# A change to a kernel

A Trainium2 kernel in raw Bass. Each change is traced through the code before it is run; then its result is given, and at the end why.

## The inputs

From the reference program:

~~~python
kernel_name = 'mk_sandwich_d1_jaxref_r8_07be8e'
~~~

The reference program's inputs, by name, type and shape:

~~~text
L0_attn_hidden_states: float32 [8, 512, 128]
L0_attn_Wq: float32 [256, 128]
L0_attn_Wk: float32 [256, 128]
L0_attn_Wv: float32 [1024, 128]
L0_attn_Wo: float32 [128, 1024]
L0_attn_g_weight: float32 [64]
L0_ffn_Wqkv: float32 [6, 128, 3072]
L0_ffn_q_scale: float32 [6, 64]
L0_ffn_k_scale: float32 [6, 64]
L0_ffn_Wo: float32 [6, 1024, 128]
L0_ffn_ln_g: float32 [6, 128]
L0_ffn_ln_b: float32 [6, 128]
L0_ffn_W1: float32 [6, 128, 682]
L0_ffn_b1: float32 [6, 682]
L0_ffn_W2: float32 [6, 341, 128]
L0_ffn_b2: float32 [6, 128]
~~~

## The kernel

This version passes the check below. Parts that the changes do not touch are left out, as marked.

~~~python
from contextlib import ExitStack
import numpy as np
import concourse.bass as bass
from concourse import mybir
F32 = mybir.dt.float32
F32R = mybir.dt.float32r
BF16 = mybir.dt.bfloat16
ACT = mybir.ActivationFunctionType
ALU = mybir.AluOpType
AX_X = mybir.AxisListType.X
NB, L, D = 8, 512, 128
DEPTH = 6
F1 = 341
FP = [(0, 114), (114, 114), (228, 113)]
# ... lines 15 to 24 stand in the diff
    CONST_COLS += _w
KEPT = CONST["bsel"][0]
STAGED = {n: CONST[n][0] - KEPT for n in ("bsel", "own", "next", "last", "mask")}
def constants():
    c = np.zeros((128, CONST_COLS), np.float32)
    def part(n):
        o, w = CONST[n]
        return c[:, o:o + w]
    eye = np.eye(128, dtype=np.float32)
    part("ident")[:] = eye
    part("cm")[:] = eye - np.float32(1.0 / 128)
    part("om")[:] = 1.0 / 128
    r = np.arange(128)
    part("tri")[:] = r[:, None] <= r[None, :]
    for k in range(2):
# ... lines 40 to 48 stand in the diff
    for i in range(8):
        for s in range(2):
            for base in (0, 16):
                part("bsel")[32 * (i % 4) + 2 * (i // 4) + s + base, 128 * i + 64 * s:128 * i + 64 * s + 64] = 1.0
            part("tsel")[64 * s:64 * s + 64, 32 * i + 4 * (i // 2) + 2 * s + i % 2] = 1.0
    part("down")[:] = r[:, None] + 32 == r[None, :]
    part("wrap")[:] = r[:, None] - 96 == r[None, :]
# ... lines 56 to 65 left out
    part("mask")[:] = np.tile(m, (1, 8))
# ... lines 67 to 72 left out
    scale = base[None, :] ** power[:, None]
# ... lines 74 to 77 left out
    tabs = [dims(cos * scale) * 8.0, dims(sin * scale) * sgn * 8.0, dims(cos / scale), dims(sin / scale) * sgn]
    for i, a in enumerate(tabs):
        part("tab")[:, 512 * i:512 * i + 512] = np.concatenate([a.T, a.T], 0)
    return c
# ... lines 82 to 88 stand in the diff
        self.line.append((stage, key))
        for i, (at, by, of, last) in enumerate(banks):
            if at is None:
                at = self.ring.pop(0)
                self.ring.append(at)
            self.hold(at, stage, key, i)
            self.busy[at] = (by, of * (n - 1) + last)
        return n
# ... lines 97 to 105 stand in the diff
        return self.rank[stage, key]
def turns(*gens):
    gens = list(gens)
    while gens:
# ... lines 110 to 120 stand in the diff
            next(g)
        except StopIteration:
            return False
    return True
def norm_stages(o, kind, b):
    o.put("N1", kind, b, banks=[(None, "n1_act", 2, 2)])
    yield
    o.put("N2", kind, b, banks=[(None, "n2_dve", 1, 1)])
    yield
    o.put("N3", kind, b)
    yield
    rel = {"in": "in_dve", "mid": "mid_dve", "x": "xa_dve", "end": "end_dve"}[kind]
    per = 2 if kind == "x" else 1
    o.put("N4", kind, b, banks=[(None, rel, 1, 1)])
# ... lines 135 to 210 stand in the diff
        o.ring.append(at)
        o.hold(at, st, (i,), 0)
        o.busy[at] = (by, value)
        o.put(st, i)
    def fill(u, k):
        if not 0 <= u < NB * DEPTH:
# ... lines 217 to 241 left out
    for n in range(-8, NS + 9):
        u, k, m, p = n // 8, n % 8, n // 2, n // 2 - 1
        even = n % 2 == 0
        scores, values = 0 <= m < NS // 2, 0 <= p < NS // 2
# ... lines 246 to 302 left out
def build(nc, xin, cst, awq, awk, awv, awo, wqkv, wo, w1, w2, vec, out):
    o = order()
    no = o.no
    with ExitStack() as ctx:
        def sb(name, shape, dt=F32, c=ctx):
            return c.enter_context(nc.sbuf_tensor(name, shape, dt))
        x1d = nc.dram_tensor("x1_scratch", (128, NB, L), F32, kind="Internal").ap()
        rootd = nc.dram_tensor("root_scratch", (2, 16, L), F32, kind="Internal").ap()
        sumd = nc.dram_tensor("sum_scratch", (2, 2, 2, L), F32, kind="Internal").ap()
        PS = ctx.enter_context(nc.psum_tensor("PS", [128, 8, 512], F32))
        bank = [PS[:, i, :] for i in range(8)]
        X = sb("X", [128, NB, L + 1])
        C = sb("C", [128, KEPT])
        VEC = sb("VEC", [128, DEPTH, 16])
# ... lines 317 to 321 left out
        N = [sb(f"N{i}", [128, 4, 4]) for i in range(3)]
        with ExitStack() as ca:
            WH = sb("WH", [128, 3072], F32R, ca)
# ... lines 325 to 340 stand in the diff
        W2 = [sb(f"W2{i}", [128, 3, 128]) for i in range(2)]
        BI = [sb(f"BI{i}", [128, 8]) for i in range(2)]
        Q = sb("Q", [128, 8, L])
# ... lines 344 to 346 left out
        TPB = sb("TPB", [128, 5, 2, L])
        TR = [sb(f"TR{i}", [128, 2, L]) for i in range(2)]
        TP = [TPB[:, i, :, :] for i in range(4)]
# ... lines 350 to 355 left out
        RS = [sb(f"RS{i}", [128, 2, L]) for i in range(2)]
        NV = sb("NV", [128, 3, 128])
        RB = [sb(f"RB{i}", [128, 2, L]) for i in range(2)]
# ... lines 359 to 367 stand in the diff
        ident, cmt = cn("ident"), cn("cm")
        class Sems(dict):
            def __missing__(self, n):
                self[n] = ctx.enter_context(nc.semaphore(n))
                return self[n]
        sem = Sems()
        class Waits:
            def __init__(self, e):
                self.e, self.seen = e, {}
            def wait_ge(self, name, value):
                if self.seen.get(name, 0) < value:
                    self.seen[name] = value
# ... lines 380 to 387 stand in the diff
            return TP[2 + b % 2][:, 0, :] if kind == "end" else T[{"in": 3, "mid": 4, "x": 5}[kind]][:, :]
        def nsq(kind, b):
            return SX[b % 2] if kind == "end" else SQ[0]
        def free(on, stage, key, i=0):
            f = o.free[stage, key, i]
            if f:
                on.wait_ge(f[0], f[1])
# ... lines 395 to 399 left out
        def sync_program(e):
            on = Waits(e)
            e.dma_start(C[:, :], cst[:, 0:KEPT]).then_inc(sem["c_in"], 16)
            e.dma_start(VEC[:, :, :], vec).then_inc(sem["vec_in"], 16)
# ... lines 404 to 407 left out
            e.dma_start(AOf[:, 2048:3072], awv).then_inc(sem["awv_in"], 16)
            e.dma_start(WOA[:, :, :], awo.rearrange("p (c d) -> p c d", c=8)).then_inc(sem["awo_in"], 16)
            for st, key in o.line:
                if st == "AL":
                    b, = key
                    if b:
                        on.wait_ge("al_pe", b)
                    e.dma_start(T[2][:, :].rearrange("p (a d) -> p a d", a=4),
                                xin[b].rearrange("(a p) d -> p a d", p=128)).then_inc(sem["x_in"], 16)
# ... lines 417 to 423 stand in the diff
                    if b > 1:
                        on.wait_ge("e3_pe", b - 1)
                    else:
                        on.wait_ge("ad_pool", o.count["AD"])
                    e.dma_start(TP[b % 2][:, 1, :], x1d[:, b, :]).then_inc(sem[f"x1_in{b % 2}"], 16)
                elif st == "E3":
                    b, = key
                    on.wait_ge("e3_act", b + 1)
                    e.dma_start(out[b].rearrange("(a p) d -> p a d", p=128),
                                TP[b % 2][:, 0, :].rearrange("p (a d) -> p a d", a=4)).then_inc(sem[f"y_out{b}"], 16)
# ... lines 434 to 448 left out
                elif st == "RB":
                    n, = key
                    q, at = n // 4, 4 * (n % 4)
# ... lines 452 to 473 left out
            for b in range(NB):
                on.wait_ge(f"y_out{b}", 16)
                on.wait_ge(f"x1_out{b}", 16)
        def tensor_program(e):
            on = Waits(e)
            def mm(dst, lhsT, rhs, start=True, stop=True, **kw):
                return e.matmul(dst, lhsT, rhs, start=start, stop=stop, **kw)
            def mm3(dst, lh, ll, rh, rl):
                mm(dst, lh, rh, True, False)
                mm(dst, lh, rl, False, False)
                return mm(dst, ll, rh, False, True)
# ... lines 485 to 488 left out
            for st, key in o.line:
                if st == "AL":
# ... lines 491 to 493 left out
                    free(on, st, key)
                    for i in range(4):
                        p = e.transpose(bk(st, key)[:, 128 * i:128 * i + 128], T[2][:, 128 * i:128 * i + 128], ident)
# ... lines 497 to 503 stand in the diff
                        on.wait_ge("ao_act", b + 1)
                    elif kind == "x":
                        on.wait_ge("az_pool", b + 1)
                    else:
                        on.wait_ge("e1_act", 2 * no("E1", b))
                    free(on, st, key)
                    mm(bk(st, key)[:, :], cmt, src[:, 0:L]).then_inc(sem["n1_pe"], 1)
                elif st == "N2":
                    kind, b = key
                    on.wait_ge("n1_act", 2 * no("N1", *key) - 1)
                    free(on, st, key)
                    g = bk(st, key)
                    for k in range(4):
                        p = mm(g[:, k:k + 1], nsq(kind, b)[:, 128 * k:128 * k + 128], cn("om"))
                    p.then_inc(sem["n2_pe"], 1)
                elif st == "N4":
                    on.wait_ge("n3_dve", 3 * no("N3", *key))
                    free(on, st, key)
# ... lines 522 to 581 stand in the diff
                elif st == "AM":
                    b, hp = key
# ... lines 584 to 599 stand in the diff
                    free(on, st, key)
                    for i in range(4):
                        p = e.transpose(bk(st, key)[:, 128 * i:128 * i + 128], TP[b % 2][:, 1, 128 * i:128 * i + 128], ident)
                    p.then_inc(sem["e3_pe"], 1)
                elif st == "WB":
# ... lines 605 to 608 left out
                    for i in range(6):
                        at = F1 * (i // 3) + FP[i % 3][0]
# ... lines 611 to 621 left out
                elif st == "SS":
# ... lines 623 to 627 left out
                    for c in range(4):
                        p = mm(nb[32 * c:32 * c + 32, 0:128], sel, SX[i % 3][:, 128 * c:128 * c + 128], i % 8 == 0, i % 8 == 7,
                               skip_group_check=True)
                    p.then_inc(sem["ss_pe"], 1)
                elif st == "VP":
                    j, = key
                    u, hf, c = j // 8, j // 4 % 2, j % 4
# ... lines 635 to 640 left out
                elif st == "S1":
# ... lines 642 to 647 left out
                    for hp in range(2 * m % 8, 2 * m % 8 + 2):
                        for c in range(4):
                            for r in range(4):
                                j = 4 * c + r
                                nq = min(64, L - 32 * j)
                                at = 256 * (hp % 2) + 64 * c
# ... lines 654 to 675 left out
                elif st == "SU":
# ... lines 677 to 680 left out
                    for sel, prev, c0 in (("own4", 0, 0), ("next4", 1, 0), ("last4", 1, 1)):
                        for t in range(4):
                            at = 512 * (t % 2) + 256 * (t // 2)
                            pt = PP[m % 2][:, at:at + 256].rearrange("p (c u a) -> p c u a", u=2, a=32)
                            p = mm(g[32 * t:32 * t + 32, c0:4, :], cn(sel), pt[:, 0:4 - c0, prev, :], not prev, c0 == 1,
                                   skip_group_check=True)
                    p.then_inc(sem["su_pe"], 1)
                elif st == "PV":
# ... lines 689 to 697 left out
                    for c in range(4):
                        for x in range(2):
                            for s in range(2):
# ... lines 701 to 704 left out
                                at = 512 * s + 256 * x + 64 * c
# ... lines 706 to 736 left out
                elif st in ("F4g", "F4a"):
                    u, i = key[0] // 3, key[0] % 3
                    l, b = lb(u)
                    at, n = FP[i]
# ... lines 741 to 745 left out
                    mm(bk(st, key)[0:n, :], W1[l % 2][:, at:at + n], XC[:, :]).then_inc(sem["f4_pe"], 1)
# ... lines 747 to 755 left out
        def vector_program(e):
            on = Waits(e)
            def rsqrt(nt, at, n, name, r):
                v, x, u, w = (nt[:, i, at:at + n] for i in range(4))
                on.wait_ge(name + "_act", 2 * r)
                e.tensor_tensor(u, v, x, ALU.mult).then_inc(sem[name + "_dve"], 1)
                on.wait_ge(name + "_dve", 3 * r - 2)
                e.scalar_tensor_tensor(u, u, -0.5, x, ALU.mult, ALU.mult).then_inc(sem[name + "_dve"], 1)
                on.wait_ge(name + "_dve", 3 * r - 1)
                e.scalar_tensor_tensor(w, u, 1.5, x, ALU.add, ALU.mult).then_inc(sem[name + "_dve"], 1)
# ... lines 766 to 773 stand in the diff
                e.tensor_tensor(u[:, :], v[:, :], x[:, :], ALU.mult).then_inc(sem[name + "_dve"], 1)
                on.wait_ge(name + "_dve", 3 * r - 2)
                e.scalar_tensor_tensor(u[:, :], u[:, :], -0.5, x[:, :], ALU.mult, ALU.mult).then_inc(sem[name + "_dve"], 1)
                on.wait_ge(name + "_dve", 3 * r - 1)
                e.scalar_tensor_tensor(x[:, :], u[:, :], 1.5, x[:, :], ALU.add, ALU.mult).then_inc(sem[name + "_dve"], 1)
# ... lines 779 to 782 left out
            e.tensor_copy(identb[:, :], ident).then_inc(sem["cc_dve"], 1)
            for n in range(6):
                src = AOf[:, 512 * n:512 * n + 512]
                c = slice(512 * n, 512 * n + 512)
                on.wait_ge("aw_act", n + 1)
                e.tensor_tensor(WL[:, c], src, WH[:, c].bitcast(F32), ALU.subtract).then_inc(sem["aw_dve"], 1)
            tb = CONST["tab"][0]
            for st, key in o.line:
                if st == "N2":
                    kind, b = key
                    r = no(st, *key)
                    on.wait_ge("n2_pe", r)
                    if kind != "end" and b:
                        on.wait_ge("n4_pe", no("N4", kind, b - 1))
                    elif kind == "end" and b > 1:
                        on.wait_ge("n4_pe", no("N4", kind, b - 2))
                    e.tensor_scalar(nbuf(*key)[:, 0, 0:4], bk(st, key)[:, 0:4], EPS, None, ALU.add).then_inc(sem["n2_dve"], 1)
                elif st == "N3":
                    rsqrt(nbuf(*key), 0, 4, "n3", no(st, *key))
                elif st == "AX":
                    b, = key
# ... lines 804 to 840 stand in the diff
                        on.wait_ge("ai2_dve", 3 * b)
                    on.wait_ge("ar_pe", 2 * b + 2)
                    e.tensor_scalar(T[10][:, :], ssb[:, :], 1.0 / 64, 4 * EPS, ALU.mult, ALU.add).then_inc(sem["ai1_dve"], 1)
                elif st == "AI2":
                    root(T[10], T[11], T[12], "ai2", no(st, *key))
                elif st == "AI3":
                    two_parts(T[12], T[13], key, st, "ai3")
                elif st == "AM":
# ... lines 849 to 855 stand in the diff
                    on.wait_ge("n1_act", 2 * no("N1", "mid", b))
                    on.wait_ge("n4_pe", no("N4", "mid", b))
                    e.tensor_tensor(T[6][:, :], T[4][:, :], bk("N4", ("mid", b))[:, :], ALU.mult).then_inc(sem["mid_dve"], 1)
                elif st == "AW":
                    b, = key
                    g = bk("N4", ("x", b))
                    on.wait_ge("zero_pool", 4)
                    on.wait_ge("n1_act", 2 * no("N1", "x", b))
                    on.wait_ge("n4_pe", no("N4", "x", b))
                    e.tensor_tensor(X[0:64, b, 0:L], T[5][0:64, :], g[0:64, :], ALU.mult).then_inc(sem["xa_dve"], 1)
                    e.tensor_tensor(X[64:128, b, 1:1 + L], T[5][64:128, :], g[64:128, :], ALU.mult).then_inc(sem["xa_dve"], 1)
                elif st == "E2":
                    b, = key
                    xc = TP[2 + b % 2][:, 0, :]
                    on.wait_ge("n1_act", 2 * no("N1", "end", b))
                    on.wait_ge("n4_pe", no("N4", "end", b))
                    e.tensor_tensor(xc, xc, bk("N4", ("end", b))[:, :], ALU.mult).then_inc(sem["end_dve"], 1)
                elif st == "WB":
                    l, = key
                    on.wait_ge("wb_pe", l + 1)
                    e.tensor_tensor(BI[l % 2][0:114, 0:6], bk(st, key)[0:114, 0:6], VEC[0:114, l, 2:8], ALU.add).then_inc(sem["wb_dve"], 1)
                elif st == "PJ":
                    i, = key
                    l, n, w = i // 128, i // 2, i % 2
                    at = CONST["tab"][0] + 1024 * w
# ... lines 881 to 937 left out
                elif st == "WO":
# ... lines 939 to 941 left out
                    x0, x1 = X[0:64, b, 0:L], X[64:128, b, 1:1 + L]
# ... lines 943 to 972 left out
                elif st == "F5":
# ... lines 974 to 976 left out
                    x0, x1 = X[0:64, b, 0:L], X[64:128, b, 1:1 + L]
# ... lines 978 to 980 left out
        def scalar_program(e):
# ... lines 982 to 989 left out
            for n in range(6):
                if n < 4:
                    on.wait_ge("rep_pool", 3 * (n // 2) + 3)
                    src = AOf[:, 512 * n:512 * n + 512]
                else:
                    on.wait_ge("awv_in", 16)
                    src = AOf[:, 512 * n:512 * n + 512]
                e.copy(WH[:, 512 * n:512 * n + 512], src).then_inc(sem["aw_act"], 1)
            for st, key in o.line:
                if st == "LD":
                    l, = key
                    if l == 0:
                        on.wait_ge("xa_dve", 16)
                        for b in range(NB):
                            on.wait_ge(f"x1_out{b}", 16)
# ... lines 1005 to 1012 left out
                    e.dma_start(WO[l % 2][:, :, :], wo[l].rearrange("(c p) d -> p c d", p=128)).then_inc(sem["wo_in"], 16)
                    for i, (at, n) in enumerate(FP):
# ... lines 1015 to 1025 stand in the diff
                    if kind == "end" and b < 2:
                        on.wait_ge("ss_pe", o.count["SS"])
                    elif r > 1:
                        on.wait_ge("n2_pe", r - 1 if kind != "end" else no("N2", "end", b - 2))
                    on.wait_ge("n1_pe", r)
# ... lines 1031 to 1036 stand in the diff
                        on.wait_ge("xa_dve", 2 * b)
                    elif kind == "end" and b > 1:
                        on.wait_ge("e2_pool", b - 1)
                    e.copy(nxc(kind, b), bk(st, key)[:, :]).then_inc(sem["n1_act"], 1)
                elif st == "N3":
                    r = no(st, *key)
                    nt = nbuf(*key)
                    on.wait_ge("n2_dve", no("N2", *key))
# ... lines 1045 to 1054 stand in the diff
                        on.wait_ge("aq_dve", r - 3)
                    on.wait_ge("aq_pe", r)
                    e.copy(T[7 + r % 3][:, :].bitcast(F32R), bk(st, key)[:, :]).then_inc(sem["aq_act"], 1)
# ... lines 1058 to 1086 stand in the diff
                        on.wait_ge("ai3_dve", b)
                    on.wait_ge("ai1_dve", b + 1)
                    ln_exp(T[11][:, :], T[10][:, :], T[12][:, :], -0.5, "ai1_act", b + 1)
                elif st == "AI3":
# ... lines 1091 to 1102 stand in the diff
                    if b > 1:
                        on.wait_ge(f"y_out{b - 2}", 16)
                    else:
                        on.wait_ge("ad_pool", o.count["AD"])
                    on.wait_ge("f5_dve", 2 * (NB * (DEPTH - 1) + b) + 2)
                    e.copy(u[0:64, :], X[0:64, b, 0:L]).then_inc(sem["e1_act"], 1)
                    e.copy(u[64:128, :], X[64:128, b, 1:1 + L]).then_inc(sem["e1_act"], 1)
                elif st == "E3":
                    b, = key
                    on.wait_ge("e3_pe", b + 1)
                    e.copy(TP[b % 2][:, 0, :], bk(st, key)[:, :]).then_inc(sem["e3_act"], 1)
                elif st == "TB":
                    table("natural_log_exp_and_others" if key[1] else "gelu_and_others")
                elif st == "PJ":
# ... lines 1117 to 1120 left out
                    e.activation(SX[i % 3][:, :], bk(st, key)[:, :], ACT.Square).then_inc(sem["pj_act"], 1)
# ... lines 1122 to 1127 left out
                elif st == "VP":
                    j, = key
                    u, hf, c = j // 8, j // 4 % 2, j % 4
# ... lines 1131 to 1134 left out
                elif st == "S3":
# ... lines 1136 to 1140 left out
                    e.activation(PP[m % 2][:, :].rearrange("p (s c) -> p s c", s=2), PS[:, 0:2, :], ACT.Exp).then_inc(sem["s3_act"], 1)
                elif st == "F1":
# ... lines 1143 to 1147 left out
                    e.activation(H[0][:, :], bk(st, key)[:, :], ACT.Square).then_inc(sem["f1_act"], 1)
                    e.copy(XC[:, :], bk(st, key)[:, :]).then_inc(sem["f1_act"], 1)
# ... lines 1150 to 1153 left out
                elif st == "F4g":
                    u, i = key[0] // 3, key[0] % 3
                    l, n = u // NB, FP[i][1]
                    if u:
                        on.wait_ge("f5_pe", u)
                    on.wait_ge("wb_dve", l + 1)
                    on.wait_ge("f4_pe", 2 * key[0] + 1)
# ... lines 1161 to 1171 stand in the diff
                src = Vf[:, 3072 + 256 * n:3328 + 256 * n].rearrange("p (h c) -> p h c", c=16)
                on.wait_ge(name, 16)
                for i in range(3):
                    e.tensor_copy(dst[:, :, 16 * i:16 * i + 16], src).then_inc(sem["rep_pool"], 1)
# ... lines 1176 to 1188 stand in the diff
                    on.wait_ge(f"x1_in{b % 2}", 16 * (b // 2) + 16)
                    on.wait_ge("end_dve", b + 1)
                    e.tensor_tensor(r, r, TP[2 + b % 2][:, 0, :], ALU.add).then_inc(sem["e2_pool"], 1)
                elif st == "WB":
                    l, = key
                    on.wait_ge("wb_pe", l + 1)
                    e.tensor_scalar(W1[l % 2][:, 0:2 * F1], W1[l % 2][:, 0:2 * F1], VEC[:, l, 0:1], None, ALU.mult).then_inc(sem["wb_pool"], 1)
                elif st == "LD" and key[0] == 0:
                    on.wait_ge("xa_dve", 16)
                    for b in range(NB):
                        on.wait_ge(f"x1_out{b}", 16)
# ... lines 1200 to 1203 left out
                elif st == "PR":
# ... lines 1205 to 1208 left out
                    e.tensor_tensor(dst, dst, RB[i // 2 % 2][:, i % 2, :], ALU.mult).then_inc(sem["pr_pool"], 1)
# ... lines 1210 to 1242 left out
def kernel(**inputs):
# ... lines 1244 to 1272 left out
    for name, a in data:
        a = _np.ascontiguousarray(a)
        arrays["in_" + name] = a
        args.append(nc.dram_tensor("in_" + name, a.shape, _mybir.dt.from_np(a.dtype), kind="ExternalInput").ap())
# ... lines 1277 to 1280 left out
~~~

## The check

Each version is built for the chip and then run in the instruction-level simulator with its race detector on. The run must end, and the outputs must be finite and agree with the reference within bounds. A version can fail by a data race, a semaphore race, a deadlock, NaN or inf, wrong values, a read of memory that it has not written, or a refusal by the build. The simulator fills memory that was never written with NaN and refuses most reads of bytes that still belong to an earlier tile. The race detector takes semaphore waits and drains, with what follows from them, as order. Queue order serves between TensorE's matmuls and transposes, except in the row-tile case below; on another engine it does not order a compute instruction's write after an earlier compute instruction's read, whatever the distance. It also counts as data races, when nothing orders them, two engines on one PSUM bank and 32-partition quadrant, reads included; two matmuls from different row tiles of one tiling mode into one bank and quadrant; and two Pool instructions in which different Q7 cores both read or both write the same 16 partitions, the cores being counted from each operand's start partition. A wait on an engine's compute instruction covers its earlier compute instructions. Most reads of SBUF or PSUM bytes last written under another tensor's name are refused, padding included.

## Change 1, to the kernel above

~~~diff
--- before.py
+++ after.py
@@ -15,10 +15,11 @@
 EPS = 1e-5
 NEG = -1.0e30
 NS = 8 * NB * DEPTH
+PARTS = [(0,), (1,), (2, 3)]
 TWIN = np.arange(64) // 2 + 32 * (np.arange(64) % 2)
 CONST = {}
 CONST_COLS = 0
-for _n, _w in (("ident", 128), ("cm", 128), ("om", 1), ("tri", 128), ("hsel", 64), ("cum", 12), ("hilo", 3), ("tsel", 256),
+for _n, _w in (("ident", 128), ("cm", 128), ("om", 1), ("tri", 128), ("hsel", 64), ("hilo", 3), ("tsel", 256),
                ("down", 128), ("wrap", 128), ("id32", 32), ("own4", 32), ("next4", 32), ("last4", 32), ("tab", 2048),
                ("bsel", 1024), ("own", 128), ("next", 128), ("last", 128), ("mask", 512)):
     CONST[_n] = (CONST_COLS, _w)
@@ -40,9 +41,6 @@
         for base in (0, 16):
             for s in range(2):
                 part("hsel")[64 * s:64 * s + 64, 32 * k + base + 2 * k + s] = 1.0
-    for j in range(3):
-        for i in range(4):
-            part("cum")[:, 4 * j + i] = float(i > j)
     part("hilo")[:, 0] = -1.0 * (r % 64 // 16 == 1)
     part("hilo")[:, 1] = -1.0 * (r % 64 // 16 == 2)
     part("hilo")[:, 2] = -1.0 * (r % 32 >= 16)
@@ -82,7 +80,7 @@
 class Order:
     def __init__(self):
         self.line, self.rank, self.count, self.bank, self.free = [], {}, {}, {}, {}
-        self.ring, self.xs, self.rr, self.busy = [0, 1], ["x0", "x1"], ["r0", "r1"], {}
+        self.ring, self.busy = [], {}
     def put(self, stage, *key, banks=()):
         n = self.count.get(stage, 0) + 1
         self.count[stage] = self.rank[stage, key] = n
@@ -97,9 +95,6 @@
     def hold(self, at, stage, key, i):
         self.bank[stage, key, i] = at
         self.free[stage, key, i] = self.busy.get(at)
-    def turn(self, ring, stage, *key):
-        ring.append(ring.pop(0))
-        self.hold(ring[-1], stage, key, 0)
     def keep(self, at, by, value):
         self.busy[at] = (by, value)
     def no(self, stage, *key):
@@ -110,11 +105,6 @@
         for g in list(gens):
             if not ahead(g):
                 gens.remove(g)
-def until(g):
-    for mark in g:
-        if mark:
-            return
-        yield
 def ahead(g, n=1):
     for _ in range(n):
         try:
@@ -135,76 +125,56 @@
     o.keep(o.bank["N4", (kind, b), 0], rel, per * (b + 1))
 def order():
     o = Order()
-    o.ring = [0, 1, 7]
-    def a_load(b):
-        o.put("AL", b, banks=[(None, "al_act", 1, 1)])
-        yield
-        yield from norm_stages(o, "in", b)
-        o.put("AX", b)
-        o.turn(o.xs, "AX", b)
-        yield
-    def a_qk(b, hf):
-        for hp in range(4 * hf, 4 * hf + 4):
+    o.ring = [6, 7]
+    def norm(kind, b):
+        rel, per = {"in": ("in_dve", 1), "mid": ("mid_dve", 1), "x": ("xa_dve", 2)}[kind]
+        return [lambda: o.put("N1", kind, b, banks=[(None, "n1_act", 2, 2)]),
+                lambda: (o.put("N2", kind, b, banks=[(None, "n2_dve", 1, 1)]), o.put("N3", kind, b)),
+                lambda: (o.put("N4", kind, b, banks=[(None, rel, 1, 1)]), o.keep(o.bank["N4", (kind, b), 0], rel, per * (b + 1)))]
+    def batch(b):
+        at = {}
+        def do(t, f, *a, **kw):
+            at.setdefault(24 * b + t, []).append(lambda: f(*a, **kw))
+        do(-36, o.put, "AL", b, banks=[(None, "al_act", 1, 1)])
+        for t, f in zip((-34, -32, -30), norm("in", b)):
+            do(t, f)
+        do(-30, o.put, "AX", b)
+        do(-27, o.put, "AC", b, banks=[(None, "ac_dve", 1, 1)])
+        for hp in range(8):
             for n in range(2):
-                o.put("AQ", b, hp, n, banks=[(None, "aq_dve", 1, 1)])
-                yield
-    def a_v(b):
-        for i in range(4):
-            for n in range(2):
-                o.put("AV", b, i, n, banks=[(None, "av_act", 1, 1)])
-            yield
-        o.keep(o.bank["AX", (b,), 0], "av_pe", 8 * (b + 1))
-        o.put("AC", b, banks=[(None, "ac_dve", 1, 1)])
-        yield
-    def a_attend(b):
+                do(3 * hp - 9 + n, o.put, "AQ", b, hp, n, banks=[(None, "aq_dve", 1, 1)])
+        for n in range(2):
+            for i in range(4):
+                do((-10, 2)[n] + 3 * i, o.put, "AV", b, i, n, banks=[(None, "av_act", 1, 1)])
+        do(13, o.put, "AR", b, 0)
+        do(25, o.put, "AR", b, 1)
+        do(25, o.put, "AI1", b)
+        do(26, o.put, "AI2", b)
+        do(28, o.put, "AI3", b)
         for hp in range(8):
-            for j in range(4):
-                o.put("AS", b, hp, j)
-                yield
-                o.put("AY", b, hp, j)
-            o.put("AE", b, hp)
-            yield
-            if hp % 4 == 3:
-                o.put("AR", b, hp // 4)
-            if hp == 3:
-                yield True
-        o.put("AI1", b)
-        yield
-        o.put("AI2", b)
-        yield
-        o.put("AI3", b)
-        o.turn(o.rr, "AI3", b)
-        yield
-        for hp in range(8):
-            o.put("AM", b, hp, banks=[(None, "am_dve", 1, 1)])
-            if hp % 2:
-                yield
-        o.keep(o.bank["AI3", (b,), 0], "am_pe", 8 * (b + 1))
-    def a_out(b):
-        o.put("AO", b, banks=[(None, "ao_act", 1, 1)])
-        yield
-        yield from norm_stages(o, "mid", b)
-        o.put("AZ", b)
-        yield
-        yield from norm_stages(o, "x", b)
-        o.put("AW", b)
-        yield
-    def a_next(b):
-        yield from a_load(b)
-        yield from a_qk(b, 0)
-    turns(a_next(0))
-    turns(a_v(0))
-    for b in range(NB):
-        att = a_attend(b)
-        gens = []
-        if b:
-            gens = [a_out(b - 1)]
-            ahead(gens[0], 1)
-        turns(until(att), a_qk(b, 1), *gens)
-        turns(att, *([a_next(b + 1)] if b + 1 < NB else []))
-        if b + 1 < NB:
-            turns(a_v(b + 1))
-    turns(a_out(NB - 1))
+            do(29 + hp // 2, o.put, "AM", b, hp, banks=[(None, "am_dve", 1, 1)])
+            do(31 + hp // 2, o.put, "AO", b, hp)
+        mid, x = norm("mid", b), norm("x", b)
+        do(36, mid[0])
+        do(38, mid[1])
+        do(40, mid[2])
+        do(40, o.put, "AZ", b)
+        do(43, x[0])
+        do(45, x[1])
+        do(47, x[2])
+        do(47, o.put, "AW", b)
+        return at
+    plans = [batch(b) for b in range(NB)]
+    for t in range(-36, 24 * NB + 24):
+        if 0 <= t + 1 < 24 * NB:
+            o.put("AS", t + 1)
+        for plan in plans:
+            for f in plan.get(t, ()):
+                f()
+        if 0 <= t < 24 * NB:
+            o.put("AY", t)
+            if t % 3 == 2:
+                o.put("AE", t // 24, t % 24 // 3)
     o.ring, o.busy = [5, 6, 7], {}
     def group(st, i, by, value):
         at = o.ring.pop(0)
@@ -325,16 +295,18 @@
             WL = sb("WL", [128, 3072], F32R, ca)
             WOA = sb("WOA", [128, 8, 128], F32, ca)
             V = sb("VA", [128, 4, 1024], F32, ca)
-            AO = sb("AO", [128, 8, L], F32, ca)
+            AO = [sb(f"AO{i}", [128, 8, L], F32, ca) for i in range(2)]
             bselr = sb("bselr", [128, 1024], F32R, ca)
-            cumt = sb("cumt", [128, 32], F32, ca)
+            cumt = [sb(f"cumt{i}", [128, 32], F32, ca) for i in range(2)]
+            CS = [sb(f"CS{i}", [128, 4], F32, ca) for i in range(2)]
+            XR = [sb(f"XR{i}", [128, L], F32, ca) for i in range(4)]
             T = [sb(f"T{i}", [128, L], F32, ca) for i in range(14)]
             SQ = [sb(f"sq{i}", [128, L], F32, ca) for i in range(5)]
-            R = {f"r{i}": sb(f"R{i}", [128, L], F32R, ca) for i in range(2)}
-            XP = {f"x{i}": (sb(f"XH{i}", [128, L + 64], F32R, ca), sb(f"XL{i}", [128, L + 64], F32R, ca)) for i in range(2)}
-            P = [sb(f"PA{i}", [128, L], F32, ca) for i in range(5)]
-            QA = sb("QA", [128, 8, L], F32R, ca)
-            KA = sb("KA", [128, 8, L], F32R, ca)
+            R = [sb(f"R{i}", [128, L], F32R, ca) for i in range(2)]
+            XP = [(sb(f"XH{i}", [128, L], F32R, ca), sb(f"XL{i}", [128, L], F32R, ca)) for i in range(2)]
+            P = [sb(f"PA{i}", [128, 2, L], F32, ca) for i in range(3)]
+            QA = sb("QA", [128, 6, L], F32R, ca)
+            KA = sb("KA", [128, 6, L], F32R, ca)
         W = [sb(f"W{i}", [128, 3072]) for i in range(2)]
         WO = [sb(f"WO{i}", [128, 8, 128]) for i in range(2)]
         W1 = [sb(f"W1{i}", [128, 688]) for i in range(2)]
@@ -359,9 +331,9 @@
         XC = sb("XC", [128, L])
         H = [sb(f"H{i}", [128, L]) for i in range(3)]
         VAR = sb("VAR", [128, 4, 4])
-        AOf = AO[:, :, :].rearrange("p a b -> p (a b)")
+        AOf = AO[0][:, :, :].rearrange("p a b -> p (a b)")
         Vf = V[:, :, :].rearrange("p a b -> p (a b)")
-        yb, ssb, nb = bank[5], bank[6], bank[4]
+        yb, ssb, nb = bank[4], bank[5], bank[4]
         def cn(n, rows=128):
             at, w = CONST[n]
             return C[0:rows, at:at + w]
@@ -380,8 +352,6 @@
                     self.e.wait_ge(sem[name], value)
         def bk(stage, key, i=0):
             return bank[o.bank[stage, key, i]]
-        def xs_of(stage, key):
-            return XP[o.bank[stage, key, 0]]
         def nbuf(kind, b):
             return N[{"in": 0, "mid": 1, "x": 2, "end": b % 2}[kind]]
         def nxc(kind, b):
@@ -417,7 +387,7 @@
                 elif st == "AZ":
                     b, = key
                     on.wait_ge("az_pool", b + 1)
-                    e.dma_start(x1d[:, b, :], T[b % 2][:, :]).then_inc(sem[f"x1_out{b}"], 16)
+                    e.dma_start(x1d[:, b, :], XR[b % 4][:, :]).then_inc(sem[f"x1_out{b}"], 16)
                 elif st == "E1":
                     b, = key
                     on.wait_ge(f"x1_out{b}", 16)
@@ -497,7 +467,7 @@
                     p.then_inc(sem["al_pe"], 1)
                 elif st == "N1":
                     kind, b = key
-                    src = TP[b % 2][:, 0, :] if kind == "end" else T[6 if kind == "mid" else b % 2]
+                    src = TP[b % 2][:, 0, :] if kind == "end" else (T[6] if kind == "mid" else XR[b % 4])
                     if kind == "in":
                         on.wait_ge("al_act", b + 1)
                     elif kind == "mid":
@@ -522,60 +492,71 @@
                     spread(bk(st, key), nbuf(*key)[:, 3, 0:4]).then_inc(sem["n4_pe"], 1)
                 elif st == "AQ":
                     b, hp, n = key
-                    xh, xl = xs_of("AX", (b,))
+                    xh, xl = XP[b % 2]
                     on.wait_ge("aw_act", 6)
                     on.wait_ge("aw_dve", 6)
                     on.wait_ge("ax_act", b + 1)
                     on.wait_ge("ax_pool", b + 1)
                     free(on, st, key)
                     c = slice(1024 * n + 128 * hp, 1024 * n + 128 * hp + 128)
-                    mm3(bk(st, key)[:, :], WH[:, c], WL[:, c], xh[:, 64:], xl[:, 64:]).then_inc(sem["aq_pe"], 1)
+                    mm3(bk(st, key)[:, :], WH[:, c], WL[:, c], xh[:, :], xl[:, :]).then_inc(sem["aq_pe"], 1)
                 elif st == "AV":
                     b, i, n = key
-                    xh, xl = xs_of("AX", (b,))
+                    xh, xl = XP[b % 2]
+                    on.wait_ge("aw_act", 6)
+                    on.wait_ge("aw_dve", 6)
+                    on.wait_ge("ax_act", b + 1)
+                    on.wait_ge("ax_pool", b + 1)
                     free(on, st, key)
                     c = slice(2048 + 512 * n, 2560 + 512 * n)
-                    k = slice(64 + 128 * i, 192 + 128 * i)
+                    k = slice(128 * i, 128 * i + 128)
                     mm3(bk(st, key)[:, :], xh[:, k], xl[:, k], WH[:, c], WL[:, c]).then_inc(sem["av_pe"], 1)
                 elif st == "AC":
                     b, = key
-                    on.wait_ge("av_act", 8 * b + 8)
+                    on.wait_ge("cs_dve", 3 * b + 3)
+                    on.wait_ge("aw_act", 6)
+                    on.wait_ge("aw_dve", 6)
+                    on.wait_ge("zero_pool", 2)
                     free(on, st, key)
                     g = bk(st, key)
-                    for h in range(8):
-                        for j in range(3):
-                            p = mm(g[:, 4 * h:4 * h + 4], V[:, j, 128 * h:128 * h + 128], cn("cum")[:, 4 * j:4 * j + 4],
-                                   h == 0 and j == 0, h == 7 and j == 2, skip_group_check=True)
+                    for hp in range(8):
+                        c = slice(2048 + 128 * hp, 2176 + 128 * hp)
+                        mm(g[:, 4 * hp:4 * hp + 4], WH[:, c].bitcast(F32), CS[b % 2][:, :], hp == 0, False, skip_group_check=True)
+                        p = mm(g[:, 4 * hp:4 * hp + 4], WL[:, c].bitcast(F32), CS[b % 2][:, :], False, hp == 7, skip_group_check=True)
                     p.then_inc(sem["ac_pe"], 1)
                 elif st == "AS":
-                    b, hp, j = key
-                    n = L - 128 * j
+                    t, = key
+                    b, hp, part = t // 24, t // 3 % 8, t % 3
                     on.wait_ge("aq_dve", no("AQ", b, hp, 1))
-                    for s in range(2):
-                        i = 2 * no(st, *key) - 2 + s
-                        r0 = 64 * s
-                        if i > 2:
-                            on.wait_ge("as_act", i - 2)
-                        mm(bank[2 + i % 3][:, 0:n], KA[r0:r0 + 64, hp, 128 * j:128 * j + 128],
-                           QA[r0:r0 + 64, hp, 128 * j:512]).then_inc(sem["as_pe"], 1)
+                    if t > 1:
+                        on.wait_ge("as_act", t - 1)
+                    for j in PARTS[part]:
+                        n, at = L - 128 * j, 256 * (j == 3)
+                        for s in range(2):
+                            r0 = 64 * s
+                            p = mm(bank[2 * (t % 2) + s][:, at:at + n], KA[r0:r0 + 64, t // 3 % 6, 128 * j:128 * j + 128],
+                                   QA[r0:r0 + 64, t // 3 % 6, 128 * j:512])
+                    p.then_inc(sem["as_pe"], 1)
                 elif st == "AY":
-                    b, hp, j = key
-                    n = L - 128 * j
-                    r = no(st, *key)
-                    if j == 0 and r > 1:
-                        on.wait_ge("ae_dve", no("AE", b, hp) - 1)
-                    for s in range(2):
-                        i = 2 * r - 2 + s
-                        h = 2 * hp + s
-                        on.wait_ge("as_dve", i + 1)
-                        p = mm(yb[64 * s:64 * s + 64, 128 * j:512], V[:, j, 64 * h:64 * h + 64], P[i % 5][:, 0:n],
-                               j == 0, j == 3)
+                    t, = key
+                    b, hp, part = t // 24, t // 3 % 8, t % 3
+                    if part == 0:
+                        on.wait_ge("av_act", no("AV", b, 3, hp // 4))
+                        if t:
+                            on.wait_ge("ae_dve", t // 3)
+                    on.wait_ge("as_dve", t + 1)
+                    for j in PARTS[part]:
+                        n, at = L - 128 * j, 256 * (j == 3)
+                        for s in range(2):
+                            h = 2 * hp + s
+                            p = mm(yb[64 * s:64 * s + 64, 128 * j:512], V[:, j, 64 * h:64 * h + 64], P[t % 3][:, s, at:at + n],
+                                   j == 0, j == 3)
                     p.then_inc(sem["ay_pe"], 1)
                 elif st == "AR":
                     b, k = key
-                    on.wait_ge("ae_act", no("AE", b, 4 * k + 3))
+                    on.wait_ge("ae_act", 8 * b + 4 * k + 4)
                     if k == 0 and b:
-                        on.wait_ge("ai1_dve", b)
+                        on.wait_ge("ao_act", b)
                     for c in range(4):
                         p = mm(ssb[32 * c:32 * c + 32, :], cn("hsel")[:, 32 * k:32 * k + 32], SQ[1 + c][:, :], k == 0, k == 1)
                     p.then_inc(sem["ar_pe"], 1)
@@ -584,16 +565,15 @@
                     on.wait_ge("cc_dve", 6)
                     on.wait_ge("ai3_dve", b + 1)
                     free(on, st, key)
-                    mm(bk(st, key)[:, :], bselr[:, 128 * hp:128 * hp + 128],
-                       R[o.bank["AI3", (b,), 0]][:, :]).then_inc(sem["am_pe"], 1)
+                    mm(bk(st, key)[:, :], bselr[:, 128 * hp:128 * hp + 128], R[b % 2][:, :]).then_inc(sem["am_pe"], 1)
                 elif st == "AO":
-                    b, = key
+                    b, hp = key
                     on.wait_ge("awo_in", 16)
-                    free(on, st, key)
-                    for i in range(8):
-                        on.wait_ge("am_dve", no("AM", b, i))
-                        p = mm(bk(st, key)[:, :], WOA[:, i, :], AO[:, i, :], i == 0, i == 7)
-                    p.then_inc(sem["ao_pe"], 1)
+                    on.wait_ge("ai1_dve", b + 1)
+                    on.wait_ge("am_dve", 8 * b + hp + 1)
+                    p = mm(ssb[:, :], WOA[:, hp, :], AO[b % 2][:, hp, :], hp == 0, hp == 7)
+                    if hp == 7:
+                        p.then_inc(sem["ao_pe"], 1)
                 elif st == "E3":
                     b, = key
                     on.wait_ge("e2_pool", b + 1)
@@ -766,8 +746,9 @@
             def two_parts(w, h, key, st, name):
                 r = no(st, *key)
                 on.wait_ge(name + "_act", r)
-                free(on, st, key)
-                e.scalar_tensor_tensor(R[o.bank[st, key, 0]][:, :], h[:, :], cn("hilo")[:, 2:3], w[:, :], ALU.mult,
+                if r > 2:
+                    on.wait_ge("am_pe", 8 * (r - 2))
+                e.scalar_tensor_tensor(R[key[0] % 2][:, :], h[:, :], cn("hilo")[:, 2:3], w[:, :], ALU.mult,
                                        ALU.add).then_inc(sem[name + "_dve"], 1)
             def root(v, u, x, name, r):
                 on.wait_ge(name.replace("2", "1") + "_act", 2 * r)
@@ -804,37 +785,46 @@
                     on.wait_ge("n1_act", 2 * no("N1", "in", b))
                     on.wait_ge("n4_pe", no("N4", "in", b))
                     e.tensor_tensor(T[3][:, :], T[3][:, :], bk("N4", ("in", b))[:, :], ALU.mult).then_inc(sem["in_dve"], 1)
+                    on.wait_ge("in_dve", b + 1)
+                    if b > 1:
+                        on.wait_ge("ac_pe", b - 1)
+                    for i in range(1, 4):
+                        e.tensor_reduce(CS[b % 2][:, i:i + 1], T[3][:, 0:128 * i], AX_X, ALU.add).then_inc(sem["cs_dve"], 1)
                 elif st == "AQ":
                     b, hp, n = key
                     r = no(st, *key)
-                    if b:
-                        on.wait_ge("as_pe", 2 * no("AS", b - 1, hp, 3))
+                    g = 8 * b + hp
+                    if g > 5:
+                        on.wait_ge("as_pe", 3 * g - 15)
                     on.wait_ge("aq_act", r)
-                    e.scalar_tensor_tensor((QA, KA)[n][:, hp, :], T[7 + r % 3][:, :], cn("hilo")[:, n:n + 1], bk(st, key)[:, :],
+                    e.scalar_tensor_tensor((QA, KA)[n][:, g % 6, :], T[7 + r % 3][:, :], cn("hilo")[:, n:n + 1], bk(st, key)[:, :],
                                            ALU.mult, ALU.add).then_inc(sem["aq_dve"], 1)
                 elif st == "AC":
                     b, = key
                     on.wait_ge("ac_pe", b + 1)
-                    if b:
-                        on.wait_ge("ae_dve", 8 * b)
-                    e.tensor_copy(cumt[:, :], bk(st, key)[:, 0:32]).then_inc(sem["ac_dve"], 1)
+                    if b > 1:
+                        on.wait_ge("ae_dve", 8 * (b - 1))
+                    e.tensor_copy(cumt[b % 2][:, :], bk(st, key)[:, 0:32]).then_inc(sem["ac_dve"], 1)
                 elif st == "AS":
-                    for s in range(2):
-                        i = 2 * no(st, *key) - 2 + s
-                        on.wait_ge("as_act", i + 1)
-                        e.scalar_tensor_tensor(P[i % 5][:, 0:128], P[i % 5][:, 0:128], 1.0, cn("tri"), ALU.add,
-                                               ALU.mult).then_inc(sem["as_dve"], 1)
+                    t, = key
+                    on.wait_ge("as_act", t + 1)
+                    if t % 3 < 2:
+                        d, x = P[t % 3][:, :, 0:128], 2
+                    else:
+                        d, x = P[t % 3][:, :, :].rearrange("p s (x c) -> p (s x) c", c=256)[:, :, 0:128], 4
+                    tri = cn("tri").rearrange("p (o c) -> p o c", o=1).broadcast_to([128, x, 128])
+                    e.scalar_tensor_tensor(d, d, 1.0, tri, ALU.add, ALU.mult).then_inc(sem["as_dve"], 1)
                 elif st == "AE":
                     b, hp = key
-                    cb = cumt[:, 4 * hp:4 * hp + 4].rearrange("p (a o) -> p a o", o=1).broadcast_to([128, 4, 128])
+                    cb = cumt[b % 2][:, 4 * hp:4 * hp + 4].rearrange("p (a o) -> p a o", o=1).broadcast_to([128, 4, 128])
                     on.wait_ge("ac_dve", b + 1)
-                    if b:
-                        on.wait_ge("ao_pe", b)
+                    if b > 1:
+                        on.wait_ge("ao_pe", b - 1)
                     else:
                         on.wait_ge("aw_dve", 6)
-                    on.wait_ge("ay_pe", no("AY", b, hp, 3))
-                    e.tensor_tensor(AO[:, hp, :].rearrange("p (a c) -> p a c", a=4), yb[:, :].rearrange("p (a c) -> p a c", a=4),
-                                    cb, ALU.add).then_inc(sem["ae_dve"], 1)
+                    on.wait_ge("ay_pe", 24 * b + 3 * hp + 3)
+                    e.tensor_tensor(AO[b % 2][:, hp, :].rearrange("p (a c) -> p a c", a=4),
+                                    yb[:, :].rearrange("p (a c) -> p a c", a=4), cb, ALU.add).then_inc(sem["ae_dve"], 1)
                 elif st == "AI1":
                     b, = key
                     if b:
@@ -849,7 +839,7 @@
                     b, hp = key
                     on.wait_ge("vec_in", 16)
                     on.wait_ge("am_pe", no(st, *key))
-                    e.scalar_tensor_tensor(AO[:, hp, :], AO[:, hp, :], VEC[:, 0, 13:14], bk(st, key)[:, :], ALU.mult,
+                    e.scalar_tensor_tensor(AO[b % 2][:, hp, :], AO[b % 2][:, hp, :], VEC[:, 0, 13:14], bk(st, key)[:, :], ALU.mult,
                                            ALU.mult).then_inc(sem["am_dve"], 1)
                 elif st == "AZ":
                     b, = key
@@ -1015,11 +1005,11 @@
                         e.dma_start(W2[l % 2][0:n, i, :], w2[l, at:at + n, :]).then_inc(sem[f"w2_in{l % 2}"], 16)
                 elif st == "AL":
                     b, = key
-                    if b > 1:
-                        on.wait_ge(f"x1_out{b - 2}", 16)
-                        on.wait_ge("n1_pe", no("N1", "x", b - 2))
+                    if b > 3:
+                        on.wait_ge(f"x1_out{b - 4}", 16)
+                        on.wait_ge("n1_pe", no("N1", "x", b - 4))
                     on.wait_ge("al_pe", b + 1)
-                    e.copy(T[b % 2][:, :], bk(st, key)[:, :]).then_inc(sem["al_act"], 1)
+                    e.copy(XR[b % 4][:, :], bk(st, key)[:, :]).then_inc(sem["al_act"], 1)
                 elif st == "N1":
                     kind, b = key
                     r = no(st, *key)
@@ -1031,6 +1021,7 @@
                     e.activation(nsq(kind, b)[:, :], bk(st, key)[:, :], ACT.Square).then_inc(sem["n1_act"], 1)
                     if kind == "in" and b:
                         on.wait_ge("ax_pool", b)
+                        on.wait_ge("cs_dve", 3 * b)
                     elif kind == "mid" and b:
                         on.wait_ge("mid_dve", b)
                     elif kind == "x" and b:
@@ -1045,10 +1036,12 @@
                     ln_exp(nt[:, 2, 0:4], nt[:, 0, 0:4], nt[:, 1, 0:4], -0.5, "n3_act", r)
                 elif st == "AX":
                     b, = key
-                    xh, xl = xs_of(st, key)
-                    free(on, st, key)
+                    xh, xl = XP[b % 2]
+                    if b > 1:
+                        on.wait_ge("aq_pe", 16 * (b - 1))
+                        on.wait_ge("av_pe", 8 * (b - 1))
                     on.wait_ge("in_dve", b + 1)
-                    e.copy(xh[:, 64:], T[3][:, :]).then_inc(sem["ax_act"], 1)
+                    e.copy(xh[:, :], T[3][:, :]).then_inc(sem["ax_act"], 1)
                 elif st == "AQ":
                     r = no(st, *key)
                     if r > 3:
@@ -1058,29 +1051,27 @@
                 elif st == "AV":
                     b, i, n = key
                     if b:
-                        on.wait_ge("ay_pe", 32 * b)
+                        on.wait_ge("ay_pe", 24 * (b - 1) + 12 + 12 * n)
                     else:
                         on.wait_ge("aw_dve", 6)
                         on.wait_ge("cc_dve", 6)
                     on.wait_ge("av_pe", no(st, *key))
                     e.copy(V[:, i, 512 * n:512 * n + 512], bk(st, key)[:, :]).then_inc(sem["av_act"], 1)
                 elif st == "AS":
-                    b, hp, j = key
-                    n = L - 128 * j
-                    for s in range(2):
-                        i = 2 * no(st, *key) - 2 + s
-                        if i > 4:
-                            on.wait_ge("ay_pe", (i - 5) // 2 + 1)
-                        on.wait_ge("as_pe", i + 1)
-                        e.activation(P[i % 5][:, 0:n], bank[2 + i % 3][:, 0:n], ACT.Square, bias=1.0,
-                                     scale=0.25).then_inc(sem["as_act"], 1)
+                    t, = key
+                    n = (512, 384, 384)[t % 3]
+                    if t > 2:
+                        on.wait_ge("ay_pe", t - 2)
+                    on.wait_ge("as_pe", t + 1)
+                    e.activation(P[t % 3][:, :, 0:n], PS[:, 2 * (t % 2):2 * (t % 2) + 2, 0:n], ACT.Square, bias=1.0,
+                                 scale=0.25).then_inc(sem["as_act"], 1)
                 elif st == "AE":
                     b, hp = key
                     r = no(st, *key)
                     if r > 4:
                         on.wait_ge("ar_pe", (r - 5) // 4 + 1)
                     on.wait_ge("ae_dve", r)
-                    e.activation(SQ[1 + hp % 4][:, :], AO[:, hp, :], ACT.Square).then_inc(sem["ae_act"], 1)
+                    e.activation(SQ[1 + hp % 4][:, :], AO[b % 2][:, hp, :], ACT.Square).then_inc(sem["ae_act"], 1)
                 elif st == "AI1":
                     b, = key
                     if b:
@@ -1091,12 +1082,12 @@
                     b, = key
                     on.wait_ge("ai2_dve", 3 * b + 3)
                     e.copy(T[13][:, :].bitcast(F32R), T[12][:, :]).then_inc(sem["ai3_act"], 1)
-                elif st == "AO":
-                    b, = key
+                elif st == "AO" and key[1] == 7:
+                    b, hp = key
                     if b:
                         on.wait_ge("az_pool", b)
                     on.wait_ge("ao_pe", b + 1)
-                    e.copy(T[6][:, :], bk(st, key)[:, :]).then_inc(sem["ao_act"], 1)
+                    e.copy(T[6][:, :], ssb[:, :]).then_inc(sem["ao_act"], 1)
                 elif st == "E1":
                     b, = key
                     u = TP[b % 2][:, 0, :]
@@ -1161,11 +1152,10 @@
                     e.activation(H[i][0:n, :], bk(st, key)[0:n, :], ACT.Gelu, bias=BI[l % 2][0:n, 3 + i:4 + i]).then_inc(sem["f4_act"], 1)
         def gpsimd_program(e):
             on = Waits(e)
-            for x in XP.values():
-                for z in x:
-                    e.memset(z[:, 0:64].bitcast(F32), 0.0)
+            for z in CS:
+                e.memset(z[:, 0:1], 0.0).then_inc(sem["zero_pool"], 1)
             e.memset(X[:, :, 0:1], 0.0)
-            e.memset(AOf[:, 0:2048], 0.0).then_inc(sem["zero_pool"], 4)
+            e.memset(AOf[:, 0:2048], 0.0).then_inc(sem["zero_pool"], 2)
             on.wait_ge("zero_pool", 4)
             for n, name in ((0, "awq_in"), (1, "awk_in")):
                 dst = AOf[:, 1024 * n:1024 + 1024 * n].rearrange("p (h c) -> p h c", c=64)
@@ -1176,13 +1166,13 @@
             for st, key in o.line:
                 if st == "AX":
                     b, = key
-                    xh, xl = xs_of(st, key)
+                    xh, xl = XP[b % 2]
                     on.wait_ge("ax_act", b + 1)
-                    e.tensor_tensor(xl[:, 64:], T[3][:, :], xh[:, 64:].bitcast(F32), ALU.subtract).then_inc(sem["ax_pool"], 1)
+                    e.tensor_tensor(xl[:, :], T[3][:, :], xh[:, :].bitcast(F32), ALU.subtract).then_inc(sem["ax_pool"], 1)
                 elif st == "AZ":
                     b, = key
                     on.wait_ge("mid_dve", b + 1)
-                    e.tensor_tensor(T[b % 2][:, :], T[b % 2][:, :], T[6][:, :], ALU.add).then_inc(sem["az_pool"], 1)
+                    e.tensor_tensor(XR[b % 4][:, :], XR[b % 4][:, :], T[6][:, :], ALU.add).then_inc(sem["az_pool"], 1)
                 elif st == "E2":
                     b, = key
                     r = TP[b % 2][:, 1, :]
~~~

### Trace

1. Hunks in order.
- `PARTS` added; const `cum` dropped (12 columns).
- `Order` loses `xs`, `rr`, `turn`; `until` goes.
- `order()` becomes a timetable of 24 ticks per batch on ring `[6, 7]`.
- Allocation: `AO`, `cumt` doubled, `CS` x2, `XR` x4, `P` 3 x [2, 512], `QA`/`KA` 6 slots, `XP` without its 64 pad.
- `yb` moves to bank 4, `ssb` to bank 5; scores use banks 0-3.
- Tensor: N1, AQ, AV, AC, AS, AY, AR, AM, AO. Vector: two_parts, AX plus `cs_dve`, AQ, AC, AS, AE, AM. Scalar: AL, N1, AX, AV, AS, AE, AO. Pool: memsets, AX, AZ. Sync: AZ source.

2. Space, in bytes per partition. Inside `ca`: WH+WL 24576, WOA 4096, V 16384, AO 32768, bselr 4096, cumt 256, CS 32 (64 if padded), XR 8192, T 28672, SQ 10240, R 4096, XP 8192, P 12288, QA+KA 24576, in all 178464. Outside: X 16416, C 3140 x 4 = 12560, VEC 384, N 192. The sum is 208016; the Trainium skill gives about 208 KiB usable, so about 4,800 remain for lines 317-321. Those are left out. The `cc_dve` count of 6 suggests `identb`, `bselr` and four mask tables; four at F32 (896 columns) take 3584 and `identb` 256 or 512. That would fit, though the lines are not visible.

3. Timetable ends. `range(-36, 216)`: the last AW is at 168+47 = 215, included; the first AL is at -36. AS(0) is put at tick -1, AS(191) at 190, and AY(191) at 191. Every stage is emitted.

4. Scores. AS(t) writes banks 2*(t%2)+s after `as_act >= t-1`, which means activation t-2, the last reader of that pair. Trips: t=0,1 are free; t=2 needs 1; t=191 needs 190. Row tile s always has its own bank, so two row tiles never share one. Part 2 writes 0:256 (j=2), then 256:384 (j=3), both with start. Does the second start spoil the first? It clears bits and not data, as the skill's PSUM page says, and nothing accumulates afterwards. The activation reads 0:384, all written. Reading two banks in one operand matches the existing `PS[:, 0:2, :]`.

5. `P[t % 3]`. Scalar waits `ay_pe >= t-2`, which is AY(t-3), itself behind `as_dve`. Vector scales blocks 0:128 for s=0,1, and in part 2 also 256:384: view (s x) with c=256, x=4. The `tri` broadcast has the matching shape. AY reads at 0 (n=512, 384, 256) and at 256 (n=128). Ranges agree.

6. `yb`. AY part 0 waits `ae_dve >= t//3`; AE(g) waits `ay_pe >= 3g+3`. Start at j=0 per half clears only its own quadrants, and j=3 stops. AE(g-1) is put at tick 3g-1, before AY(3g), so no cycle forms.

7. QA/KA slots. AQ(g) with g>5 waits `as_pe >= 3g-15`: g=6 gives 3, the end of g=0; g=63 gives 174 = 3*57+3. AS uses `t//3 % 6`, the same slot. AQ is put at 3g-9 and 3g-8, AS(3g) at 3g-1, and AS(3g-16) at 3g-17. All dependencies lie earlier in the line.

8. V. AV(b,i,n) overwrites heads of hp 4n..4n+3 after `ay_pe >= 24(b-1)+12+12n`. For b=1: 12 and 24. AV(b,0,0) is at 24b-10 against AY(24b-13), and n=1 starts at 24b+2 against AY(24b-1). AY reads after `av_act` for i=3 of its half, put at 24b-1 or 24b+11, ahead of AY(24b) and AY(24b+12).

9. Prefix sums. Could `CS` be read unwritten or stale? Column 0 comes from Pool, and AC waits `zero_pool >= 2`, met by two single increments in one queue before the AOf memset adds 2. Columns 1-3 wait `cs_dve >= 3b+3`. Rewriting waits `ac_pe >= b-1`, which is AC(b-2). The sums of T[3][0:128i] are taken after `in_dve >= b+1`; N1's next write to T[3] now waits `cs_dve >= 3b` and `ax_pool >= b`. WH^T CS + WL^T CS equals the former sum of V over earlier blocks. The first matmul with start clears the bank's bits, later columns overwrite first, then add. The argument order of `tensor_reduce` has no printed precedent.

10. `cumt[b%2]` waits `ae_dve >= 8(b-1)`, so batch b-2 is consumed. `XP[b%2]` waits `aq_pe >= 16(b-1)` and `av_pe >= 8(b-1)`: AQ of b-2 ends at 24b-35, before AX at 24b-30, and both counters are batch-monotone. Pool's `xl` follows `ax_act`.

11. `ssb` is shared by AR and AO. AR(b,0) at +13 and AR(b,1) at +25; AI1 reads at +25; AO waits `ai1_dve >= b+1` and runs at +31..+34; Scalar copies it; AR(b+1,0) at +37 waits `ao_act >= b+1`. Does AO of b-1 fall between AR(b,0) and AR(b,1)? It sits at 24b+7..24b+10, before +13. No accumulation is broken and no two engines meet on bank 5.

12. `AO[b%2]`: AE waits `ao_pe >= b-1` (batch b-2), or `aw_dve` for staging when b<2. Scalar's square read reaches AM through `ae_act`, `ar_pe`, AI1. R[b%2] waits `am_pe >= 8(b-1)`. SQ slots: AE(b,4) waits `ar_pe >= 2b+1`, from AR at 24b+13, before its tick 24b+14.

13. Norms and ring. N1 of rank r waits `n2_pe r-1`; is N2 always earlier? Modulo 24: mid N1 12, N2 14; in N1 14, N2 16; x N1 19, N2 21. On the tie at 14 the mid batch is b and the in batch b+3, and plans run in batch order, so N2 comes first. Each N4 is followed by its consumer (AX, AZ, AW) in the same list, so a release never lies behind its waiter. AQ's bank is released by `aq_dve`, behind Scalar's read.

14. `XR[b%4]` is rewritten after `x1_out{b-4}` and N1 x of b-4, at 24b-53, before AL at 24b-36. T[6] still waits `az_pool`.

15. Later phase: bank 4 as `nb` now follows Vector's AE reads, and bank 5 Scalar's and Vector's. The Scalar LD at l=0 waits `xa_dve >= 16` and every `x1_out`, downstream of all phase-A reads. The SS and PJ waits are left out, but they need weights loaded behind that LD.

16. Weighing: no race, cycle or wrong range was found. The riskiest new access is the shared `ssb`, closed by `on.wait_ge("ao_act", b)` and `on.wait_ge("ai1_dve", b + 1)`. What stays uncertain is about 5 KB of SBUF for unseen tensors and hidden lines. The forecast is a pass.

Verdict before the run: it passes the check (chance of passing: 82 in 100).

### Result

The version deadlocked.

~~~text
DeadlockException: Deadlock detected!
simulate(): machine quiescent with 57 timeline(s) still parked — deadlock:
  core 0 I-47771: parked on SemWait { wait: SyncWait { sync_type: semaphore, id: 170, ant_name: Some("ae_dve"), wait_mode: sem_ge_imm, wait_value: Some(8), wait_reg: None }, receive_overhead_ns: 7 }
  core 0 I-56222: parked on SemWait { wait: SyncWait { sync_type: semaphore, id: 162, ant_name: Some("av_pe"), wait_mode: sem_ge_imm, wait_value: Some(12), wait_reg: None }, receive_overhead_ns: 8 }
  core 0 I-5938: parked on SemWait { wait: SyncWait { sync_type: semaphore, id: 161, ant_name: Some("ac_dve"), wait_mode: sem_ge_imm, wait_value: Some(3), wait_reg: None }, receive_overhead_ns: 29 }
[cut]
~~~

## Trying a fix

The message, cut after three waits, shows `ae_dve` at 8, `av_pe` at 12 and `ac_dve` at 3. Vector waits in AC(2) for `on.wait_ge("ae_dve", 8 * (b - 1))`, which is 8. That count is its own AE(0, 7), put at tick 23, while `do(-27, o.put, "AC", ...)` puts AC(2) at 48-27 = 21. Vector waits for an instruction behind it in its own queue. Ring `[6, 7]` hands AC(2)'s bank to AV(1, 3, 0) at tick 23, so Tensor parks on `ac_dve` 3 and Scalar's copy, AV number 12, on `av_pe`. The wait itself is needed, since `cumt[b % 2]` is still read. AC(b) must follow AE(b-2, 7) at 24b-25; a tick runs its plans before its AE, so -24 is the first offset that serves. A third `cumt` would cost space. The other printed waits recount as pointing backwards in the line.

~~~diff
--- before.py
+++ after.py
@@ -140,5 +140,5 @@
             do(t, f)
         do(-30, o.put, "AX", b)
-        do(-27, o.put, "AC", b, banks=[(None, "ac_dve", 1, 1)])
+        do(-24, o.put, "AC", b, banks=[(None, "ac_dve", 1, 1)])
         for hp in range(8):
             for n in range(2):
~~~

AC(2) now stands at tick 24, behind AE(0, 7) at 23, and every AC(b) still precedes its first reader AE(b, 0) at 24b+2. `CS[b % 2]` is rewritten at 24b-30, long after AC(b-2) at 24b-72. The ring's banks shift, but their releases are computed from the same order, and no space is added. The remaining risk is a race or wrong value in later batches that the deadlock hid; a pass is likely. Chance of passing: 87 in 100.

The patched version passed the check.

The run confirms that AC(b) at 24b-24, behind AE(b-2,7) at 24b-25, ends the deadlock, and no second fault showed; the patched version was not run on a chip. The patch cures the fault: the `ae_dve` wait stays, and the stage moves. It gives up three ticks of AC's lead over AE(b,0). A third `cumt`, with its indices and wait changed to match, was another place to mend, and no run tested it.

## Why change 1 failed

The deciding rule is order in the code plus the Trainium skill's PSUM page: the VectorE queue is strict FIFO, so an instruction can wait only for Vector work issued before it. Before the change, `a_v(b)` put AC(b) after the whole attention of b-1 had been emitted, so the `ae_dve` count that its single `cumt` needed always lay earlier in the line. A chip would hang too (not run).

The trace in hindsight. Step 10 went wrong: "`cumt[b%2]` waits `ae_dve >= 8(b-1)`, so batch b-2 is consumed." It checked that the wait covers the earlier reader and assumed that the reader stands earlier in the line. The same step compared ticks for `XP` (24b-35 against 24b-30) but not for `cumt`, where 24b-27 against 24b-25 would have shown the reader two ticks later on the same queue.

Step 16's "no race, cycle or wrong range was found" inherits the error. The tick comparisons in steps 7, 8 and 12 hold, and the patched version passed with those lines unchanged.

To carry over. When a timetable replaces nested generators, compare for every wait the tick of the waiting stage with the tick of the stage that increments the semaphore, waits on the engine's own semaphore included; a wait that covers the right reader still deadlocks if that reader is issued later on the same in-order queue.
